# A change to a kernel

A Trainium2 kernel in raw Bass. Each change is traced through the code before it is run; then its result is given, and at the end why.

## The inputs

From the reference program:

~~~python
kernel_name = 'mk_adj_ffn_d4_adj_r2_c92a9f'
~~~

The reference program's inputs, by name, type and shape:

~~~text
x: float32 [2048, 128]
adj: int32 [2048, 2048]
L0_gnn_W: float32 [128, 128]
L0_gnn_b: float32 [128]
L0_ffn_W_in: float32 [128, 644]
L0_ffn_conv_w: float32 [384, 4]
L0_ffn_conv_b: float32 [384]
L0_ffn_dt_bias: float32 [4]
L0_ffn_A_log: float32 [4]
L0_ffn_D: float32 [4]
L0_ffn_norm_w: float32 [256]
L0_ffn_W_out: float32 [256, 128]
L0_ffn_W_lin: float32 [128, 128]
L0_ffn_b_lin: float32 [128]
L1_gnn_W1: float32 [128, 128]
L1_gnn_b1: float32 [128]
L1_gnn_W2: float32 [128, 128]
L1_gnn_b2: float32 [128]
L1_gnn_W3: float32 [128, 128]
L1_gnn_b3: float32 [128]
L1_gnn_a: float32 [2, 128]
L1_ffn_Wg: float32 [128, 8]
L1_ffn_bg: float32 [8]
L1_ffn_W1: float32 [8, 128, 256]
L1_ffn_b1: float32 [8, 256]
L1_ffn_W2: float32 [8, 256, 128]
L1_ffn_b2: float32 [8, 128]
L2_gnn_Wq: float32 [128, 128]
L2_gnn_Wk: float32 [128, 128]
L2_ffn_attention_mask: float32 [8, 1, 1, 2048]
L2_ffn_wr: float32 [128, 1]
L2_ffn_br: float32 [1]
L2_ffn_w1: float32 [128, 512]
L2_ffn_b1: float32 [512]
L2_ffn_w2: float32 [512, 128]
L2_ffn_b2: float32 [128]
L3_gnn_W: float32 [128, 128]
L3_gnn_a: float32 [256, 1]
L3_ffn_Wt: float32 [512, 128]
L3_ffn_bt: float32 [512]
L3_ffn_sl_cvx: float32 [512, 8]
L3_ffn_of_cvx: float32 [512, 8]
L3_ffn_sl_ccv: float32 [512, 8]
L3_ffn_of_ccv: float32 [512, 8]
L3_ffn_alpha: float32 [512]
L3_ffn_Wc: float32 [128, 512]
L3_ffn_bc: float32 [512]
L3_ffn_Wg: float32 [128, 512]
L3_ffn_bg: float32 [512]
L3_ffn_Wd: float32 [512, 128]
L3_ffn_bd: float32 [128]
~~~

## The kernel

This version passes the check below. Parts that the changes do not touch are left out, as marked.

~~~python
import numpy as np
import concourse.bass as bass
from concourse import mybir
from contextlib import ExitStack
F32 = mybir.dt.float32
BF16 = mybir.dt.bfloat16
I32 = mybir.dt.int32
ALU = mybir.AluOpType
ACT = mybir.ActivationFunctionType
AX = mybir.AxisListType.X
P = 128
N = 2048
D = 128
T = N // P
BLK = 512
NB = N // BLK
TB = T // NB
EPS = 1e-5
DEBUG = 0
LAYERS = 8
DIN, DST, KC, NH, HD = 256, 64, 4, 4, 64
XB = DIN + DST
# ... lines 23 to 25 left out
KSEL = N // 2 - 1
FF, PP = 512, 8
FT = FF // P
NEG = -1e30
FILL = -3.0e38
def build(nc, ins, out, dbg):
    with ExitStack() as ctx:
        def sb(name, shape, dt=F32):
            return ctx.enter_context(nc.sbuf_tensor(name, shape, dt))
        def sem(name):
            return ctx.enter_context(nc.semaphore(name))
        ps = ctx.enter_context(nc.psum_tensor("ps", [P, 8, BLK], F32))
# ... lines 38 to 59 left out
        XT = xnT[:, 4:4 + N]
        W = {}
        def weight(name, shape):
            W[name] = sb("w_" + name, shape)
            return W[name]
# ... lines 65 to 79 left out
        weight("alpha", [P, FT]); weight("Wc", [P, FF]); weight("bc", [P, FT])
        weight("Wg", [P, FF]); weight("bgt", [P, FT]); weight("Wd", [P, FT, D]); weight("bd", [P, D])
        AR = 19300
        W2E_AT = AR - HT1 * D
        arena = sb("arena", [P, AR])
        at = [0]
        def lay(*shape, dt=F32, parts=P, fresh=False, to=None):
            if fresh:
                at[0] = 0
            if to is not None:
                at[0] = to
            size = int(np.prod(shape))
            words = size if dt == F32 else (size + 1) // 2
            v = arena[0:parts, at[0]:at[0] + words]
            at[0] += words
            assert at[0] <= AR, at[0]
            if dt != F32:
                v = v.bitcast(dt)[:, 0:size]
            names = "abcd"[:len(shape)]
            if len(shape) > 1:
                v = v.rearrange(f"p ({' '.join(names)}) -> p {' '.join(names)}", **dict(zip(names, shape)))
            return v
# ... lines 102 to 110 left out
        def in_turn(eng, name, s, ins_):
            steps[name] += 1
            ins_.then_inc(s, 1)
            eng.wait_ge(s, steps[name])
        n_w = [0]
        block = ctx.enter_context(nc.Block())
        def bcast(v, n):
            return v.unsqueeze(len(v.shape)).broadcast_to(list(v.shape) + [n])
        stage_adj = lay(4, N, fresh=True).bitcast(I32)
        V0 = lay(T, D)
# ... lines 121 to 128 left out
        XS_END = at[0]
        sz = lay(T, DIN)
        lay(2 * (KC - 1))
        CT = lay(N, parts=DST)
        conv_bc = xn[:, :, :].rearrange("p t d -> p (t d)")
        BT = conv_bc[0:DST, :]
        xdt = lay(2, DIN); xdd = lay(2, DIN)
        ROWIN_AT = at[0]
        rowin = lay(2, NH, P)
        EM = lay(2, NH, P)
# ... lines 139 to 143 left out
        DI = lay(NH, P)
        MAMBA_END = at[0]
        raw = lay(2, KC - 1 + N, to=XS_END)
        conv_x = [lay(N, to=ROWIN_AT), lay(N, to=MAMBA_END)]
        conv = conv_x + [conv_bc]
        CONV_ORDER = (2, 0, 1)
        RZ = 5
        yT = lay(2, 2, P, to=0)
        wol_ps = sem("wol_ps"); wol_ready = sem("wol_ready");
        raw_ps = sem("raw_ps"); raw_read = sem("raw_read"); conv_done = sem("conv_done"); silu_done = sem("silu_done")
# ... lines 154 to 163 left out
        def attention_memory(tag, heads, dh, ring, bias_cols):
# ... lines 165 to 183 left out
            a["end"] = at[0]
            a["banks"] = 1 if 6 * w1 <= BLK else 2
            a["sets"] = 8 // (4 * a["banks"])
            a["turn"] = 1 if tag == "g1" else 2
            a.update(once)
            for s in ("v_ps", "v_ready", "row_ps", "row_ready", "xp_ready", "m1_ready", "m2_pool", "m2_dve", "m_used", "acc_read"):
# ... lines 190 to 192 left out
        assert A1["end"] <= W2E_AT, (A1["end"], W2E_AT)
        w2e = lay(HT1, D, to=W2E_AT)
        w2e_loaded = sem("w2e_loaded")
        A3 = attention_memory("g3", 1, 128, 8, 2)
        elu_m = lay(T, D, to=0)
        h3 = lay(T, D, to=T * (D + 2))
        elu_ready = sem("elu_ready"); elu_exp = sem("elu_exp")
        hT1 = lay(4, 2, BLK, fresh=True)
# ... lines 201 to 208 left out
        RE = 6
        Kt = lay(T, D, fresh=True)
        KnT = lay(N); QT = lay(N)
        Er = lay(RE, BLK)
        xn1 = lay(T, D + 1)
        qs = lay(8, T)
        sqj = lay(D)
        ab = lay(4, T)
        kq_ps = sem("kq_ps"); kq_read = sem("kq_read"); QT_ps = sem("QT_ps"); QT_ready = sem("QT_ready")
        norm_sq = sem("norm_sq"); norm_sqrt = sem("norm_sqrt"); kn_ready = sem("kn_ready")
        KnT_ps = sem("KnT_ps"); KnT_ready = sem("KnT_ready"); xn1_ready = sem("xn1_ready")
        sc_ps = sem("sc_ps"); sc_exp = sem("sc_exp"); p_ready = sem("p_ready"); p_used = sem("p_used")
        a2_read = sem("a2_read")
        wcol = lay(T, fresh=True)
        wrow = lay(N)
        junk = lay(N + P)
        rank = lay(4, T)
        sw = lay(T)
        hT2 = lay(2, H2 // P, BLK)
        w_ps = sem("w_ps"); wcol_ready = sem("wcol_ready"); wrow_ps = sem("wrow_ps"); wrow_ready = sem("wrow_ready")
        h2_ps = sem("h2_ps"); h2_ready = sem("h2_ready"); o2_ps = sem("o2_ps"); o2_read = sem("o2_read")
        GF = 32
        NG = D // GF
        xg = lay(NG, N, dt=BF16, parts=3 * GF, fresh=True)
        xp3 = lay(3, N, dt=BF16)
        res = lay(N)
        rise_m = lay(N + BLK * 2, to=NG * N // 2)
        rise0 = lay(N)
        rise1 = lay(2, N)
        oddc = lay(2, N)
        line_a = [lay(N, to=0), lay(N), lay(N)]
        line_b = [lay(N), lay(N), lay(N)]
        cvx = lay(N); ccv = lay(N); line = lay(N)
        big = mask[:, :, :].rearrange("p t n -> p (t n)").bitcast(F32)
        acc = big[:, 0:FT * N].rearrange("p (f n) -> p f n", f=FT)
        CL, G = ([big[:, FT * N + (2 * k + g) * N:FT * N + (2 * k + g + 1) * N] for k in range(2)] for g in range(2))
        xp3_ready = sem("xp3_ready"); xg_in = sem("xg_in"); sel_ready = sem("sel_ready"); rise_table = sem("rise_table")
        bias_ready = sem("bias_ready"); fill_done = sem("fill_done"); bd_added = sem("bd_added")
        diff_ps = sem("diff_ps"); odd_ps = sem("odd_ps"); even_ps = sem("even_ps"); pair_ps = sem("pair_ps")
        odd_copied = sem("odd_copied"); rise_pe = sem("rise_pe"); rise_pool = sem("rise_pool"); sum_ready = sem("sum_ready")
        single_step = sem("single_step"); pair_step = sem("pair_step"); sum_step = sem("sum_step")
        lines_table = sem("lines_table"); line_ready = sem("line_ready")
        pair_line = sem("pair_line"); pair_used = sem("pair_used")
        c_ps = sem("c_ps"); c_read = sem("c_read"); fused_ready = sem("fused_ready"); f_ps = sem("f_ps")
        x_summed = sem("x_summed"); sa_ready = sem("sa_ready")
        ld = []
        def load(eng, dst, src):
            ld.append(1)
            eng.dma_start(dst, src).then_inc(w_loaded, 16)
        small_loads = [
            ("win", "win"), ("woutT", "woutT"), ("wlin", "wlin"), ("W1n", "W1n"), ("W2n", "W2n"),
            ("wg", "wg"), ("w1e", "w1e"), ("wqT", "wqT"), ("wkT", "wkT"), ("w1m", "w1m"), ("W3WT", "W3WT"),
            ("Wc", "Wc"), ("Wg", "Wg"), ("b2r", "b2r"), ("wr", "wr"), ("w2m", "w2m"), ("Wt", "Wt"), ("Wd", "Wd"),
            ("slx", "slx"), ("ofx", "ofx"), ("slc", "slc"), ("ofc", "ofc"), ("bt", "bt"), ("alpha", "alpha"),
            ("bc", "bc"), ("bgt", "bgt"), ("b1m", "b1m"), ("b1c", "b1c"), ("nw", "nw"), ("convb", "convb"),
            ("b12", "b12"), ("a3", "a3"), ("convw", "convw")]
        row_loads = ["dtb", "alog", "Dh", "blin", "bg", "br", "b2m", "bd"]
        N_W = len(small_loads) + len(row_loads) + 1 + 4 + 1 + 1
        def dump(sp, q):
            if DEBUG and q < LAYERS:
                sp.wait_ge(x_ready, q + 1)
                sp.dma_start(dbg[q].rearrange("(t p) d -> p t d", p=P), x[:, :, :]).then_inc(dbg_done, 16)
                sp.wait_ge(dbg_done, 16 * (q + 1))
        @block.sync
        def _(sp):
# ... lines 274 to 280 left out
                load(sp, W[name][:], ins[src])
            for name in row_loads:
                load(sp, W[name][:], ins[name].partition_broadcast(P))
            load(sp, W["vbias"][:, 0:D], ins["b3"].partition_broadcast(P))
            load(sp, W["WVu"][:, 0:D], ins["W3T"])
            load(sp, W["WVu3"][:, 0:D], ins["W3W"])
            sp.wait_ge(consts, 1)
            for h in range(2):
                load(sp, W["A1"][64 * h:64 * h + 64, h:h + 1], ins["a"][h, 0:64].unsqueeze(1))
                load(sp, W["A2"][64 * h:64 * h + 64, h:h + 1], ins["a"][h, 64:128].unsqueeze(1))
            assert len(ld) == N_W, (len(ld), N_W)
            if LAYERS > 1:
                sp.wait_ge(silu_done, 1)
                sp.dma_start(CT, conv_bc[DST:2 * DST, :]).then_inc(ct_in, 16)
            dump(sp, 0)
            if LAYERS > 2:
                sp.wait_ge(x_ready, 2)
                sp.dma_start(w2e, ins["w2e"]).then_inc(w2e_loaded, 16)
            for q in range(1, 7):
                dump(sp, q)
            if LAYERS > 7:
                sp.wait_ge(xp3_ready, 1)
                for g in range(NG):
                    for k in range(3):
                        sp.dma_start(xg[k:3 * (GF - 1) + k + 1:3, g, :], xp3[g * GF:(g + 1) * GF, k, :]).then_inc(xg_in, 16)
            if LAYERS < 8:
                sp.wait_ge(x_ready, LAYERS)
                sp.dma_start(out.rearrange("(t p) d -> p t d", p=P), x[:, :, :]).then_inc(out_done, 16)
                sp.wait_ge(out_done, 16)
            else:
                for b in range(NB):
                    sp.wait_ge(x_ready, 7 + b + 1)
                    sp.dma_start(out[b * BLK:(b + 1) * BLK, :].rearrange("(t p) d -> p t d", p=P),
                                 x[:, b * TB:(b + 1) * TB, :]).then_inc(out_done, 16)
                sp.wait_ge(out_done, 16 * NB)
        @block.gpsimd
        def _(pool):
            def pin(i):
                in_turn(pool, "pool", pool_step, i)
            pin(pool.memset(W["A1"][:], 0.0))
            pool.memset(W["A2"][:], 0.0).then_inc(consts, 1)
            pin(pool.memset(ident[:], 0.0))
            pin(pool.affine_select(out=ident[:], in_=ident[:], compare_op=ALU.not_equal, fill=1.0, base=0,
                                   pattern=[[-1, P]], channel_multiplier=1))
            pin(pool.tensor_copy(identb[:], ident[:]))
            pin(pool.memset(ones[:], 1.0))
            pin(pool.affine_select(out=upper[:], in_=ones[:], compare_op=ALU.is_ge, fill=0.0, base=0,
                                   pattern=[[1, P]], channel_multiplier=-1))
            pin(pool.affine_select(out=tri[:], in_=ones[:], compare_op=ALU.is_gt, fill=0.0, base=0,
# ... lines 330 to 336 left out
            pin(pool.affine_select(out=selx[:], in_=selx[:], compare_op=ALU.is_ge, fill=0.0, base=0,
                                   pattern=[[-3, GF]], channel_multiplier=1))
            pin(pool.affine_select(out=selx[:], in_=selx[:], compare_op=ALU.is_ge, fill=0.0, base=2,
                                   pattern=[[3, GF]], channel_multiplier=-1))
            pool.tensor_tensor(seld[:], selx[:, 0:GF:2], selx[:, 1:GF:2], ALU.subtract).then_inc(sel_ready, 1)
            pool.memset(xnT[:, 0:4], 0.0).then_inc(consts, 1)
            if LAYERS > 1:
# ... lines 344 to 350 left out
                def rowin_of(c):
                    if c >= 2:
                        pool.wait_ge(row_ps, c - 1)
                    pool.tensor_tensor(rowin[:, c % 2, :, :], negtri[:].unsqueeze(1).broadcast_to([P, NH, P]),
                                       bcast(small[:, 9, c * NH:(c + 1) * NH], P), ALU.add).then_inc(rowin_ready, 1)
                rowin_of(0)
# ... lines 357 to 369 left out
            def attention(a):
                max_over_tokens(a)
                for n in range(a["heads"] * NB * T):
                    if n % 3 < 2:
                        b, jt, r = n // T % NB, n % T, n % a["ring"]
                        pool.wait_ge(a["m1_ready"], n + 1)
                        pool.tensor_tensor(a["M2"][:, r, :], mask[:, jt, b * BLK:(b + 1) * BLK], a["M1"][:, r, :],
                                           ALU.subtract).then_inc(a["m2_pool"], 1)
            def max_over_tokens(a):
                pool.wait_ge(a["smax_ready"], a["turn"])
                pool.partition_all_reduce(a["S"], a["smax"], P, bass.bass_isa.ReduceOp.max).then_inc(a["S_ready"], 1)
# ... lines 381 to 384 left out
            def tropical():
                pool.wait_ge(x_ready, 7)
                for f in range(FT):
                    pool.memset(acc[:, f, :], FILL).then_inc(fill_done, 1)
                def pair(j, slot):
                    pool.wait_ge(rise_pool, j * 2 + 1)
                    pool.tensor_tensor(rise0, rise0, oddc[:, slot, :], ALU.add).then_inc(sum_ready, 1)
                    pool.wait_ge(rise_pool, j * 2 + 2)
                    pool.tensor_tensor(rise1[:, slot, :], rise1[:, slot, :], oddc[:, slot, :], ALU.add).then_inc(sum_ready, 1)
                with pool.Fori(0, D // 4) as i:
                    for s in range(2):
                        pair(i * 2 + s, s)
                for n in range(6 * FT):
                    k = n % 3
                    pool.wait_ge(line_ready, 2 * n + 2)
                    pool.tensor_tensor(line_a[k], line_b[k], line_a[k],
                                       ALU.add if n % 6 < 3 else ALU.subtract).then_inc(pair_line, 1)
            if LAYERS > 7:
                tropical()
        @block.tensor
        def _(pe):
            mm, tr = pe.matmul, pe.transpose
            def norm_transposes(q):
                for t in range(T):
                    if t % 3 < 2:
                        pe.wait_ge(xn_ready, 11 * q + t - t // 3 + 1)
                    else:
                        pe.wait_ge(xn_act, 5 * q + t // 3 + 1)
                    i = tr(ps[:, t // 4, (t % 4) * P:(t % 4 + 1) * P], xn[:, t, :], ident[:])
                    if t % 4 == 3:
                        i.then_inc(xnT_ps, 1)
            def tok(t):
                return XT[:, t * P:(t + 1) * P]
# ... lines 418 to 425 left out
            def gather(half, i, jt):
                m = mm(ps[:, i, 0:3 * D + 1], mask[:, jt, (half * 8 + i) * P:(half * 8 + i + 1) * P],
                       XP0[:, jt, 0:3 * D + 1], start=(jt == 0), stop=(jt == T - 1))
                if jt == T - 1:
                    m.then_inc(agg_ps, 1)
# ... lines 431 to 482 left out
                def rows(c):
                    pe.wait_ge(rowin_ready, c + 1)
                    if c >= 2:
                        pe.wait_ge(M_ready, c - 1)
                    for h in range(NH):
                        i = tr(ps[:, c % 2, h * P:(h + 1) * P], rowin[:, c % 2, h, :], ident[:])
                    i.then_inc(row_ps, 1)
                    mm(ps[:, 2 + c % 2, 0:P], BT[:, c * P:(c + 1) * P], CT[:, c * P:(c + 1) * P],
                       start=True, stop=True).then_inc(G_ps, 1)
# ... lines 492 to 529 left out
            def attention(a, q, wv, nv):
                heads, w1, ring = a["heads"], a["w1"], a["ring"]
                pe.wait_ge(x_ready, q)
                if q == 2:
                    for k, (w, av) in enumerate((("W1n", "A1"), ("W2n", "A2"))):
                        mm(ps[:, 4, 2 * k:2 * k + 2], W[w][:], W[av][:], start=True, stop=True, skip_group_check=True)
                        i = mm(ps[:, 4, 4 + 2 * k:6 + 2 * k], W["b12"][:, k:k + 1].broadcast_to([P, P]), W[av][:],
                               start=True, stop=True, skip_group_check=True)
                else:
                    i = mm(ps[:, 4, 0:2], W["W3WT"][:], W["a3"][:], start=True, stop=True)
                i.then_inc(a["u_ps"], 1)
                norm_transposes(q)
                pe.wait_ge(xnT_ready, NB * (q + 1))
                pe.wait_ge(a["u_ready"], a["turn"])
                for t in range(T):
                    if t >= 4:
                        pe.wait_ge(a["v_ready"], t - 3)
                    mm(ps[:, 4 + t % 4, 0:nv], tok(t), wv[:], start=True, stop=True).then_inc(a["v_ps"], 1)
                pe.wait_ge(a["v_ready"], T)
                for h in range(heads):
                    if h:
                        pe.wait_ge(a["row_ready"], NB * h)
                    for t in range(T):
                        i = tr(ps[:, t // 4, (t % 4) * P:(t % 4 + 1) * P],
                               a["VS"][:, t, D + h:D + h + 1].broadcast_to([P, P]), ident[:])
                        if t % 4 == 3:
                            i.then_inc(a["row_ps"], 1)
                pe.wait_ge(a["row_ready"], NB * heads)
                n = 0
                for k in range(heads * NB):
                    h = k // NB
                    if k >= a["sets"]:
                        pe.wait_ge(a["acc_read"], k - a["sets"] + 1)
                    if k % NB == 0:
                        pe.wait_ge(a["xp_ready"], h + 1)
                    for jt in range(T):
                        if n % 3 < 2:
                            pe.wait_ge(a["m2_pool"], n - n // 3 + 1)
                        else:
                            pe.wait_ge(a["m2_dve"], n // 3 + 1)
                        for i in range(4):
                            for s, M in enumerate((a["M1"], a["M2"])):
                                bank = (k % a["sets"]) * 4 * a["banks"] + i * a["banks"] + (s if a["banks"] == 2 else 0)
                                col = s * 3 * w1 if a["banks"] == 1 else 0
                                m = mm(ps[:, bank, col:col + 3 * w1], M[:, n % ring, i * P:(i + 1) * P],
                                       a["XP"][h][:, jt, s, :, :].rearrange("p k c -> p (k c)"),
                                       start=(jt == 0 and (s == 0 or a["banks"] == 2)), stop=(jt == T - 1), skip_group_check=True)
                        m.then_inc(a["m_used"], 1)
                        n += 1
# ... lines 579 to 587 left out
                def up(u):
                    b, e = units[u]
                    for k in range(2):
                        n = 2 * u + k
                        if n >= 4:
                            pe.wait_ge(h1_ready, n - 3)
                        mm(ps[:, n % 4, :], W["w1e"][:, (2 * e + k) * P:(2 * e + k + 1) * P],
                           XT[:, b * BLK:(b + 1) * BLK], start=True, stop=True).then_inc(h1_ps, 1)
# ... lines 596 to 649 left out
                def score(n):
                    b, jt = items[n]
                    if n >= 2:
                        pe.wait_ge(sc_exp, n - 1)
                    mm(ps[:, n % 2, :], QT[:, jt * P:(jt + 1) * P], KnT[:, b * BLK:(b + 1) * BLK],
                       start=True, stop=True).then_inc(sc_ps, 1)
                def apply(n):
                    b, jt = items[n]
                    pe.wait_ge(p_ready, n + 1)
                    if jt == 0 and b:
                        pe.wait_ge(a2_read, b)
                    for i in range(4):
                        m = mm(ps[:, 2 + i, 0:D + 1], Er[:, n % RE, i * P:(i + 1) * P], xn1[:, jt, :],
                               start=(jt == 0), stop=(jt == T - 1))
                    m.then_inc(p_used, 1)
# ... lines 665 to 672 left out
            def depths():
# ... lines 674 to 679 left out
                for t in range(T):
                    i = tr(ps[:, t // 4, (t % 4) * P:(t % 4 + 1) * P], wcol[:, t:t + 1].broadcast_to([P, P]), ident[:])
                    if t % 4 == 3:
                        i.then_inc(wrow_ps, 1)
                pe.wait_ge(wrow_ready, NB)
                HTILES = H2 // P
                def up(b):
                    for k in range(HTILES):
                        n = b * HTILES + k
                        if n >= 4:
                            pe.wait_ge(h2_ready, n - 3)
                        mm(ps[:, n % 4, :], W["w1m"][:, k * P:(k + 1) * P], XT[:, b * BLK:(b + 1) * BLK],
                           start=True, stop=True).then_inc(h2_ps, 1)
                def down(b):
                    pe.wait_ge(h2_ready, (b + 1) * HTILES)
                    for i in range(4):
                        t = 4 * b + i
                        if t >= 4:
                            pe.wait_ge(o2_read, t - 3)
                        for k in range(HTILES):
                            m = mm(ps[:, 4 + t % 4, 0:D], hT2[:, b % 2, k, i * P:(i + 1) * P], W["w2m"][:, k, :],
                                   start=(k == 0), stop=(k == HTILES - 1))
                        m.then_inc(o2_ps, 1)
                up(0)
                for b in range(NB):
                    if b + 1 < NB:
                        up(b + 1)
                    down(b)
            if LAYERS > 5:
                depths()
            if LAYERS > 6:
                attention(A3, 6, W["WVu3"], D + 2)
            def tropical():
                norm_transposes(7)
                pe.wait_ge(xg_in, 16 * 3 * NG)
                pe.wait_ge(sel_ready, 1)
                def spread(bank, sel, g, half, stop=True):
                    for b in range(2):
                        c = half * 2 + b
                        m = mm(ps[:, bank + b, :], sel.broadcast_to([3 * GF, P]), xg[:, g, c * BLK:(c + 1) * BLK],
                               start=True, stop=stop)
                    return m
                def add(bank, src):
                    for b in range(2):
                        m = mm(ps[:, bank + b, :], ident[:], src[:, b * BLK:(b + 1) * BLK], start=False, stop=True)
                    return m
                def pair(j, i, g, first=False):
                    even, odd, diff = selx[:, bass.ds(i * 2, 1)], selx[:, bass.ds(i * 2 + 1, 1)], seld[:, bass.ds(i, 1)]
                    if not first:
                        pe.wait_ge(pair_step, j * 3 - 1)
                    spread(4, odd, g, 0).then_inc(odd_ps, 1)
                    if not first:
                        pe.wait_ge(pair_step, j * 3)
                    spread(6, odd, g, 1).then_inc(odd_ps, 1)
                    if not first:
                        pe.wait_ge(rise_pool, j * 2)
                    spread(0, diff, g, 0).then_inc(diff_ps, 1)
                    spread(2, diff, g, 1).then_inc(diff_ps, 1)
                    pe.wait_ge(odd_copied, j * 2 + 1)
                    spread(4, even, g, 0).then_inc(even_ps, 1)
                    pe.wait_ge(odd_copied, j * 2 + 2)
                    spread(6, odd, g, 0, stop=False)
                    pe.wait_ge(rise_pe, j * 3 + 1)
                    add(6, rise_m[:, 0:N // 2]).then_inc(pair_ps, 1)
                    pe.wait_ge(single_step, j * 2 + 1)
                    spread(4, odd, g, 1, stop=False)
                    pe.wait_ge(rise_pe, j * 3 + 2)
                    add(4, rise_m[:, N // 2:N]).then_inc(pair_ps, 1)
                    pe.wait_ge(pair_step, j * 3 + 1)
                    spread(6, odd, g, 1, stop=False)
                    pe.wait_ge(rise_pe, j * 3 + 3)
                    add(6, rise_m[:, N:]).then_inc(pair_ps, 1)
                for g in range(NG):
                    if g == 0:
                        pair(0, 0, 0, first=True)
                    with pe.Fori(int(g == 0), GF // 2) as i:
                        pair(i + g * (GF // 2), i, g)
                def classical(h):
                    f, g = divmod(h, 2)
                    w = ("Wc", "Wg")[(f + g) % 2]
                    for b in range(NB):
                        if h:
                            pe.wait_ge(c_read, (h - 1) * NB + b + 1)
                        mm(ps[:, b, :], W[w][:, f * P:(f + 1) * P], XT[:, b * BLK:(b + 1) * BLK],
                           start=True, stop=True).then_inc(c_ps, 1)
                def down(n, parts):
                    for b in range(NB):
                        if n:
                            pe.wait_ge(x_summed, n)
                        for t in range(b * TB, (b + 1) * TB):
                            for k, (a, w) in enumerate(parts):
                                m = mm(ps[:, 4 + b, (t % TB) * D:(t % TB + 1) * D], a[:, t * P:(t + 1) * P], W["Wd"][:, w, :],
                                       start=(k == 0), stop=(k == len(parts) - 1))
                        m.then_inc(f_ps, 1)
                pe.wait_ge(rise_pool, D)
                classical(0)
                classical(1)
                pe.wait_ge(c_read, 2 * NB)
                pe.wait_ge(pair_step, 3 * D // 2)
                down(0, [(CL[0], 0)])
                ahead = 2
                for f in range(FT):
                    while ahead < min(2 * f + 6, 2 * FT):
                        classical(ahead)
                        ahead += 1
                    pe.wait_ge(fused_ready, f + 1)
                    if f + 1 < FT:
                        pe.wait_ge(c_read, 2 * (f + 2) * NB)
                        down(f + 1, [(acc[:, f, :], f), (CL[(f + 1) % 2], f + 1)])
                    else:
                        down(f + 1, [(acc[:, f, :], f)])
            if LAYERS > 7:
                tropical()
        @block.scalar
        def _(act):
            A = act.activation
            def ain(i):
                in_turn(act, "act", act_step, i)
            for jt in range(4):
                act.dma_start(stage_adj[:, jt, :], ins["adjT"][jt * P:(jt + 1) * P, :]).then_inc(adj_in[jt], 16)
            def norm(q):
                act.wait_ge(var_ready, q + 1)
                A(lnv[:, 1, :], lnv[:, 0, :], ACT.Sqrt).then_inc(sqrt_ready, 1)
                act.wait_ge(shift_ready, q + 1)
                for t in range(2, T, 3):
                    A(xn[:, t, :], x[:, t, :], ACT.Identity, bias=lnv[:, 3, t:t + 1], scale=lnv[:, 2, t:t + 1]).then_inc(xn_act, 1)
                for b in range(NB):
                    act.wait_ge(xnT_ps, NB * q + b + 1)
                    A(XT[:, b * BLK:(b + 1) * BLK], ps[:, b, :], ACT.Copy).then_inc(xnT_ready, 1)
# ... lines 809 to 819 left out
                def conv_input(u):
                    m = CONV_ORDER[u]
                    if u == 2:
                        act.wait_ge(conv_done, 1)
                    for b in range(NB):
                        act.wait_ge(raw_ps, u * NB + b + 1)
                        A(raw[:, u % 2, KC - 1 + b * BLK:KC - 1 + (b + 1) * BLK], ps[:, 4 * (u % 2) + b, :], ACT.Copy)
                        A(conv[m][:, b * BLK:(b + 1) * BLK], ps[:, 4 * (u % 2) + b, :], ACT.Identity,
                          bias=W["convb"][:, m:m + 1], scale=W["convw"][:, m, KC - 1:KC]).then_inc(raw_read, 1)
# ... lines 829 to 866 left out
            def attention(a, q):
                norm(q)
                act.wait_ge(a["arg_ready"], a["turn"])
                A(a["ex"].rearrange("p k h t -> p (k h t)"), a["arg"].rearrange("p k h t -> p (k h t)"), ACT.Exp).then_inc(a["ex_ready"], 1)
                for h in range(a["heads"]):
                    for b in range(NB):
                        act.wait_ge(a["row_ps"], h * NB + b + 1)
                        A(a["row"][h][:, b * BLK:(b + 1) * BLK], ps[:, b, :], ACT.Copy).then_inc(a["row_ready"], 1)
# ... lines 875 to 910 left out
            def depths():
                norm(5)
                for b in range(NB):
                    act.wait_ge(wrow_ps, b + 1)
                    A(wrow[:, b * BLK:(b + 1) * BLK], ps[:, b, :], ACT.Copy).then_inc(wrow_ready, 1)
                for n in range(NB * (H2 // P)):
                    b, k = divmod(n, H2 // P)
                    act.wait_ge(h2_ps, n + 1)
                    if b >= 2 and k == 0:
                        act.wait_ge(o2_ps, 4 * (b - 1))
                    A(hT2[:, b % 2, k, :], ps[:, n % 4, :], ACT.Gelu_apprx_tanh, bias=W["b1m"][:, k:k + 1]).then_inc(h2_ready, 1)
# ... lines 922 to 927 left out
            def tropical():
                norm(7)
                A(sa[:, 0, :], W["alpha"][:], ACT.Sigmoid).then_inc(sa_ready, 1)
                act.wait_ge(rise_table, 1)
                def pair(j, slot, before=2):
                    A(bias[:, slot, :], rise[:, bass.ds(j, 1), :].rearrange("p o k -> p (o k)"), ACT.Copy).then_inc(bias_ready, 1)
                    if before > 1:
                        act.wait_ge(sum_ready, j * 2 - 2)
                    for n in range(2):
                        h = slice(n * N // 2, (n + 1) * N // 2)
                        act.wait_ge(odd_ps, j * 2 + (n + 1))
                        A(oddc[:, slot, h], ps_wide[:, 1, h], ACT.Copy).then_inc(odd_copied, 1)
                    act.wait_ge(bias_ready, j + 1)
                    for n, (f, half) in enumerate(((2, 0), (2, 1), (3, 1))):
                        if n < 2:
                            act.wait_ge(diff_ps, j * 2 + (n + 1))
                        A(rise_m[:, n * N // 2:(n + 1) * N // 2], ps_wide[:, 0, half * N // 2:(half + 1) * N // 2], ACT.Relu,
                          bias=bias[:, slot, f:f + 1]).then_inc(rise_pe, 1)
                    if before:
                        act.wait_ge(sum_step, j * 2 - 1)
                    A(rise0, ps_wide[:, 0, :], ACT.Relu, bias=bias[:, slot, 0:1]).then_inc(rise_pool, 1)
                    A(rise1[:, slot, :], ps_wide[:, 0, :], ACT.Relu, bias=bias[:, slot, 1:2]).then_inc(rise_pool, 1)
                pair(0, 0, before=0)
                pair(1, 1, before=1)
                with act.Fori(1, D // 4) as i:
                    for s in range(2):
                        pair(i * 2 + s, s)
                def classical(h):
                    f, g = divmod(h, 2)
                    dst, fn, b0 = ((CL, ACT.Gelu, "bc"), (G, ACT.Sigmoid, "bgt"))[(f + g) % 2]
                    for b in range(NB):
                        act.wait_ge(c_ps, h * NB + b + 1)
                        A(dst[f % 2][:, b * BLK:(b + 1) * BLK], ps[:, b, :], fn, bias=W[b0][:, f:f + 1]).then_inc(c_read, 1)
                classical(0)
                classical(1)
                act.wait_ge(lines_table, 4)
                act.wait_ge(sum_step, D)
                act.wait_ge(pair_step, 3 * D // 2)
                act.wait_ge(single_step, D)
                for f in range(FT):
                    for k in range(6):
                        n, side, q = 6 * f + k, k // 3, k % 3
                        of = (2 * q + 1, 2 * q)[side]
                        if k == 3 and f + 1 < FT:
                            if f:
                                act.wait_ge(fused_ready, f)
                                act.wait_ge(f_ps, NB * f)
                            classical(2 * f + 2)
                        if k == 4 and f + 1 < FT:
                            classical(2 * f + 3)
                        if n >= 3:
                            act.wait_ge(pair_used, n - 2)
                        A(line_a[n % 3], acc[:, f, :], ACT.Relu, bias=doffs[:, side, f, q:q + 1],
                          scale=dslope[:, side, f, q:q + 1]).then_inc(line_ready, 1)
                        A(line_b[n % 3], acc[:, f, :], ACT.Identity, bias=offs[:, side, f, of:of + 1],
                          scale=W[("slx", "slc")[side]][:, f, of:of + 1]).then_inc(line_ready, 1)
# ... lines 984 to 986 left out
        def _(dve):
            V = nc.vector
            def din(i):
                in_turn(dve, "dve", dve_step, i)
            def newton_rsqrt(v, s, r, tmp):
                din(V.reciprocal(r, s))
                din(V.tensor_tensor(tmp, v, r, ALU.mult))
                din(V.tensor_tensor(tmp, tmp, s, ALU.add))
                din(V.tensor_scalar(tmp, tmp, 0.5, None, ALU.mult))
                din(V.reciprocal(r, tmp))
            counted = set()
            def moments(tiles):
                for t in tiles:
                    i = V.bn_stats(stats[:, t, :], x[:, t, :])
                    counted.add(t)
                return i
# ... lines 1003 to 1019 left out
            def cast(jt):
                dve.wait_ge(adj_in[jt % 4], 16 * (jt // 4 + 1))
                V.tensor_scalar(mask[:, jt, :], stage_adj[:, jt % 4, :], 1.0, None, ALU.is_equal).then_inc(mask_ready, 1)
# ... lines 1023 to 1036 left out
            for t in range(T):
# ... lines 1038 to 1045 left out
                i = V.scalar_tensor_tensor(x[:, t, :], R0[:, t % 8, :], rdeg[:, t:t + 1], x[:, t, :], ALU.mult, ALU.add)
                i.then_inc(agg_read if t < T - 1 else x_ready, 1)
            dve.wait_ge(x_ready, 1)
            dve.wait_ge(w_loaded, 16 * N_W)
            def mamba():
# ... lines 1051 to 1055 left out
                def convolve(u):
                    m = CONV_ORDER[u]
                    dve.wait_ge(raw_read, (u + 1) * NB)
                    for k in range(KC - 1):
                        i = V.scalar_tensor_tensor(conv[m], raw[:, u % 2, k:k + N], W["convw"][:, m, k:k + 1], conv[m],
                                                   ALU.mult, ALU.add)
                        if k < KC - 2:
                            din(i)
                    i.then_inc(conv_done, 1)
                def h4(u):
                    return u.rearrange("p (c h) -> p c h", h=NH)
                dve.wait_ge(dt_ps, 1)
                V.tensor_tensor(h4(v[0]), h4(ps[:, 5, 0:T * NH]), W["dtb"][:].unsqueeze(1).broadcast_to([P, T, NH]), ALU.add).then_inc(dt_read, 1)
                dve.wait_ge(dt_read, 1)
                din(V.tensor_scalar(v[1], v[0], -1.0, None, ALU.mult))
# ... lines 1071 to 1098 left out
                def weigh(c):
                    dve.wait_ge(E_ready, c + 1)
                    dve.wait_ge(G_ps, c + 1)
                    V.tensor_tensor(EM[:, c % 2, :, :], EM[:, c % 2, :, :],
                                    ps[:, 2 + c % 2, 0:P].unsqueeze(1).broadcast_to([P, NH, P]), ALU.mult).then_inc(M_ready, 1)
                weigh(0)
                hq = "p (h q) -> p h q"
# ... lines 1106 to 1128 left out
                for c in range(T):
# ... lines 1130 to 1133 left out
                    V.scalar_tensor_tensor(x[:, c, :], ps[:, 2 + c % 2, 0:D], k[:, 3 * T + c:3 * T + c + 1], x[:, c, :],
                                           ALU.mult, ALU.add).then_inc(mo_read if c < T - 1 else x_ready, 1)
                dve.wait_ge(x_ready, 2)
            if LAYERS > 1:
                mamba()
            def attention(a, q, nv):
# ... lines 1140 to 1170 left out
                def values(h):
                    Fv, XP = a["Fv"], a["XP"][h]
                    for k in range(2):
                        V.tensor_tensor(Fv[:, :, k, 0:dh], VS[:, :, h * dh:(h + 1) * dh], bcast(ex[:, k, h, :], dh), ALU.mult)
                        i = V.tensor_copy(Fv[:, :, k, dh:w1], ex[:, k, h, :].unsqueeze(2))
                    din(i)
                    din(V.tensor_copy(XP[:, :, :, 0, :], Fv))
                    din(V.tensor_tensor(Fv, Fv, XP[:, :, :, 0, :], ALU.subtract))
                    din(V.tensor_copy(XP[:, :, :, 1, :], Fv))
                    V.tensor_tensor(XP[:, :, :, 2, :], Fv, XP[:, :, :, 1, :], ALU.subtract).then_inc(a["xp_ready"], 1)
                    dve.wait_ge(a["xp_ready"], h + 1)
                values(0)
                def masks(k, jt):
                    h, b = divmod(k, NB)
                    n = k * T + jt
                    if jt == 0:
                        dve.wait_ge(a["row_ready"], NB * h + b + 1)
                    if n >= ring:
                        dve.wait_ge(a["m_used"], n - ring + 1)
                    mk = mask[:, jt, b * BLK:(b + 1) * BLK]
                    V.scalar_tensor_tensor(a["M1"][:, n % ring, :], a["row"][h][:, b * BLK:(b + 1) * BLK],
                                           a["thr"][:, h, jt:jt + 1], mk, ALU.is_ge, ALU.mult).then_inc(a["m1_ready"], 1)
                    if n and n % 3 == 0:
                        other(n - 1)
                def other(n):
                    b, jt = n // T % NB, n % T
                    dve.wait_ge(a["m1_ready"], n + 1)
                    V.tensor_tensor(a["M2"][:, n % ring, :], mask[:, jt, b * BLK:(b + 1) * BLK], a["M1"][:, n % ring, :],
                                    ALU.subtract).then_inc(a["m2_dve"], 1)
                def evacuate(k):
# ... lines 1201 to 1216 left out
                    if q == 6:
                        m = V.tensor_tensor(h3[:, 4 * b:4 * b + 4, :], a["num"][:, :, 0:dh], bcast(a["rd"], dh), ALU.mult)
                        din(m)
                    else:
                        din(V.tensor_tensor(a["num"][:, :, 0:dh], a["num"][:, :, 0:dh], bcast(a["rd"], dh), ALU.mult))
                        xv = x[:, 4 * b:4 * b + 4, h * dh:(h + 1) * dh]
# ... lines 1223 to 1236 left out
            def experts():
# ... lines 1238 to 1241 left out
                din(V.tensor_tensor(gates[:, :, 0:E1], ps[:, 4, 0:T * E1].rearrange("p (t e) -> p t e", e=E1),
                                    W["bg"][:].unsqueeze(1).broadcast_to([P, T, E1]), ALU.add))
                for t in range(T):
                    i = V.max(emask[:, t, :], gates[:, t, 0:E1])
# ... lines 1246 to 1253 left out
                for u in range(NB * E1):
# ... lines 1255 to 1263 left out
                    for i in range(4):
                        m = V.scalar_tensor_tensor(x[:, 4 * b + i, :], ps[:, 4 + u % 2, i * D:(i + 1) * D],
                                                   emask[:, 4 * b + i, e:e + 1], x[:, 4 * b + i, :], ALU.mult, ALU.add)
                    m.then_inc(o1_read if u < NB * E1 - 1 else x_ready, 1)
                    dve.wait_ge(*((o1_read, n) if u < NB * E1 - 1 else (x_ready, 4)))
                    if e == E1 - 1 and b < NB - 1:
                        moments(range(4 * b, 4 * b + 4))
            if LAYERS > 3:
                experts()
            def cosine():
# ... lines 1274 to 1297 left out
                def evacuate(b):
                    dve.wait_ge(p_used, T * (b + 1))
                    for i in range(4):
                        m = V.reciprocal(ab[:, 2, 4 * b + i:4 * b + i + 1], ps[:, 2 + i, D:D + 1])
                    din(m)
                    din(V.tensor_tensor(ab[:, 2, 4 * b:4 * b + 4], ab[:, 2, 4 * b:4 * b + 4], ab[:, 0, 4 * b:4 * b + 4], ALU.mult))
                    for i in range(4):
                        t = 4 * b + i
                        m = V.scalar_tensor_tensor(x[:, t, :], ps[:, 2 + i, 0:D], ab[:, 2, t:t + 1], x[:, t, :], ALU.mult, ALU.add)
                    m.then_inc(a2_read if b < NB - 1 else x_ready, 1)
                for n in range(NB * T):
                    b, jt = divmod(n, T)
# ... lines 1310 to 1320 left out
            def depths():
# ... lines 1322 to 1340 left out
                for t in range(T):
                    dve.wait_ge(o2_ps, t + 1)
                    din(V.tensor_tensor(junk[:, 0:D], ps[:, 4 + t % 4, 0:D], W["b2m"][:], ALU.add))
                    V.scalar_tensor_tensor(x[:, t, :], junk[:, 0:D], sw[:, t:t + 1], x[:, t, :], ALU.mult,
                                           ALU.add).then_inc(o2_read if t < T - 1 else x_ready, 1)
                    if t < T - 1:
                        dve.wait_ge(o2_read, t + 1)
                        moments([t])
                dve.wait_ge(x_ready, 6)
            if LAYERS > 5:
                depths()
            def elu():
                V.tensor_scalar(elu_m, h3, 0.0, None, ALU.min).then_inc(elu_ready, 1)
                din(V.scalar_tensor_tensor(x[:, :, :], h3, 0.0, x[:, :, :], ALU.max, ALU.add))
                dve.wait_ge(elu_exp, 1)
                V.scalar_tensor_tensor(x[:, :, :], elu_m, -1.0, x[:, :, :], ALU.add, ALU.add).then_inc(x_ready, 1)
                dve.wait_ge(x_ready, 7)
            if LAYERS > 6:
                attention(A3, 6, D + 2)
                elu()
            def tropical():
                norm(7)
                dve.wait_ge(xnT_ready, 8 * NB)
                din(V.tensor_copy(xp3[:, 0, :], XT))
                din(V.tensor_tensor(res, XT, xp3[:, 0, :], ALU.subtract))
                din(V.tensor_copy(xp3[:, 1, :], res))
                V.tensor_tensor(xp3[:, 2, :], res, xp3[:, 1, :], ALU.subtract).then_inc(xp3_ready, 1)
                V.tensor_tensor(rise[:].rearrange("p j f -> p f j"), W["Wt"][:, :, 0:D:2], W["Wt"][:, :, 1:D:2],
                                ALU.subtract).then_inc(rise_table, 1)
                dve.wait_ge(xn_ready, 8 * 11)
                dve.wait_ge(xn_act, 8 * 5)
                V.tensor_tensor(x[:, :, :], x[:, :, :], W["bd"][:].unsqueeze(1).broadcast_to([P, T, D]),
                                ALU.add).then_inc(bd_added, 1)
                for side, sl in enumerate((W["slx"], W["slc"])):
                    i = V.tensor_tensor(offs[:, side], sl[:], bcast(W["bt"][:], PP), ALU.mult)
                din(i)
                for side, of in enumerate((W["ofx"], W["ofc"])):
                    i = V.tensor_tensor(offs[:, side], offs[:, side], of[:], ALU.add)
                din(i)
                for side, sl in enumerate((W["slx"], W["slc"])):
                    V.tensor_tensor(dslope[:, side], sl[:, :, 0:PP:2], sl[:, :, 1:PP:2], ALU.subtract).then_inc(lines_table, 1)
                V.tensor_tensor(doffs[:], offs[:, :, :, 0:PP:2], offs[:, :, :, 1:PP:2], ALU.subtract).then_inc(lines_table, 1)
                dve.wait_ge(sa_ready, 1)
                V.tensor_scalar(sa[:, 1, :], sa[:, 0, :], -1.0, 1.0, ALU.mult, ALU.add).then_inc(lines_table, 1)
                lo, hi = slice(0, N // 2), slice(N // 2, N)
                dve.wait_ge(fill_done, FT)
                def step(f, cols, src, feature):
                    return V.scalar_tensor_tensor(acc[:, f, cols], src, W["Wt"][:, f, bass.ds(feature, 1)],
                                                  acc[:, f, cols], ALU.add, ALU.max)
                def last_sum(j, slot, f, second=False):
                    dve.wait_ge(sum_ready, j * 2 + (f + 1))
                    if second:
                        dve.wait_ge(sum_step, j * 2 + (f - 1))
                    step(f, slice(0, N), rise1[:, slot, :] if f else rise0, j * 2 + 1).then_inc(sum_step, 1)
                def pair(j, slot, before=2):
                    dve.wait_ge(even_ps, j + 1)
                    if before:
                        dve.wait_ge(single_step, j * 2)
                    step(3, lo, ps_wide[:, 1, lo], j * 2).then_inc(single_step, 1)
                    if before:
                        last_sum(j - 1, 1 - slot, 0, second=before > 1)
                    dve.wait_ge(pair_ps, j * 3 + 1)
                    if before:
                        dve.wait_ge(pair_step, j * 3 - 2)
                    step(2, lo, ps_wide[:, 1, hi], j * 2 + 1).then_inc(pair_step, 1)
                    dve.wait_ge(single_step, j * 2 + 1)
                    step(3, lo, oddc[:, slot, lo], j * 2 + 1).then_inc(single_step, 1)
                    dve.wait_ge(pair_ps, j * 3 + 2)
                    if before:
                        dve.wait_ge(pair_step, j * 3 - 1)
                    step(2, hi, ps_wide[:, 1, lo], j * 2 + 1).then_inc(pair_step, 1)
                    dve.wait_ge(pair_ps, j * 3 + 3)
                    if before:
                        dve.wait_ge(pair_step, j * 3)
                    step(3, hi, ps_wide[:, 1, hi], j * 2 + 1).then_inc(pair_step, 1)
                    if before:
                        last_sum(j - 1, 1 - slot, 1, second=before > 1)
# ... lines 1418 to 1428 left out
                def take(dst, op):
                    nonlocal used
                    dve.wait_ge(pair_line, used + 1)
                    V.tensor_tensor(dst, dst, line_a[used % 3], op).then_inc(pair_used, 1)
                    used += 1
                    dve.wait_ge(pair_used, used)
                def own_line(dst, side, f, p):
                    din(V.tensor_scalar(dst, acc[:, f, :], W[("slx", "slc")[side]][:, f, p:p + 1],
                                        offs[:, side, f, p:p + 1], ALU.mult, ALU.add))
                def add_out(f):
                    dve.wait_ge(f_ps, NB * (f + 1))
                    V.tensor_tensor(x[:, :, :], x[:, :, :], ps[:, 4:8, :].rearrange("p b (t d) -> p (b t) d", t=TB),
                                    ALU.add).then_inc(x_summed, 1)
                    dve.wait_ge(x_summed, f + 1)
                for f in range(FT):
                    if f:
                        dve.wait_ge(fused_ready, f)
# ... lines 1446 to 1457 left out
                for b in range(NB):
                    dve.wait_ge(f_ps, NB * FT + b + 1)
                    V.tensor_tensor(x[:, b * TB:(b + 1) * TB, :], x[:, b * TB:(b + 1) * TB, :],
                                    ps[:, 4 + b, :].rearrange("p (t d) -> p t d", t=TB), ALU.add).then_inc(x_ready, 1)
            if LAYERS > 7:
                tropical()
def layout(i):
    def tiles(w):
        return w.reshape(-1, P, w.shape[-1]).transpose(1, 0, 2)
    def cols(v):
        return v.reshape(-1, P).T
    win = i["L0_ffn_W_in"]
    order = np.concatenate([win[:, 0:DIN], win[:, 2 * DIN + 2 * DST:], win[:, DIN:2 * DIN + 2 * DST]], axis=1)
    return {
# ... lines 1472 to 1488 left out
        "alpha": cols(i["L3_ffn_alpha"]), "Wc": i["L3_ffn_Wc"], "bc": cols(i["L3_ffn_bc"]),
        "Wg": i["L3_ffn_Wg"], "bgt": cols(i["L3_ffn_bg"]), "Wd": tiles(i["L3_ffn_Wd"]), "bd": i["L3_ffn_bd"],
    }
def kernel(**inputs):
# ... lines 1493 to 1496 left out
    for name, a in layout({k: np.asarray(v) for k, v in inputs.items()}).items():
        a = np.ascontiguousarray(a)
        arrays[f"in_{name}"] = a
        aps[name] = nc.dram_tensor(f"in_{name}", a.shape, mybir.dt.from_np(a.dtype), kind="ExternalInput").ap()
    out = nc.dram_tensor("out_dram", (N, D), F32, kind="ExternalOutput").ap()
    dbg = nc.dram_tensor("dbg_dram", (8, N, D), F32, kind="ExternalOutput").ap() if DEBUG else None
# ... lines 1503 to 1506 left out
~~~

## The check

Each version is built for the chip and then run in the instruction-level simulator with its race detector on. The run must end, and the outputs must be finite and agree with the reference within bounds. A version can fail by a data race, a semaphore race, a deadlock, NaN or inf, wrong values, a read of memory that it has not written, or a refusal by the build. The simulator fills memory that was never written with NaN and refuses most reads of bytes that still belong to an earlier tile.

## Change 1, to the kernel above

~~~diff
--- before.py
+++ after.py
@@ -232,8 +232,7 @@
         xg = lay(NG, N, dt=BF16, parts=3 * GF, fresh=True)
         xp3 = lay(3, N, dt=BF16)
         res = lay(N)
-        rise_m = lay(N + BLK * 2, to=NG * N // 2)
-        rise0 = lay(N)
+        rise0 = res
         rise1 = lay(2, N)
         oddc = lay(2, N)
         line_a = [lay(N, to=0), lay(N), lay(N)]
@@ -241,9 +240,10 @@
         cvx = lay(N); ccv = lay(N); line = lay(N)
         big = mask[:, :, :].rearrange("p t n -> p (t n)").bitcast(F32)
         acc = big[:, 0:FT * N].rearrange("p (f n) -> p f n", f=FT)
+        rise_m = big[:, FT * N:FT * N + 3 * N // 2]
         CL, G = ([big[:, FT * N + (2 * k + g) * N:FT * N + (2 * k + g + 1) * N] for k in range(2)] for g in range(2))
         xp3_ready = sem("xp3_ready"); xg_in = sem("xg_in"); sel_ready = sem("sel_ready"); rise_table = sem("rise_table")
-        bias_ready = sem("bias_ready"); fill_done = sem("fill_done"); bd_added = sem("bd_added")
+        bias_ready = sem("bias_ready"); fill_done = sem("fill_done"); xg_first = sem("xg_first")
         diff_ps = sem("diff_ps"); odd_ps = sem("odd_ps"); even_ps = sem("even_ps"); pair_ps = sem("pair_ps")
         odd_copied = sem("odd_copied"); rise_pe = sem("rise_pe"); rise_pool = sem("rise_pool"); sum_ready = sem("sum_ready")
         single_step = sem("single_step"); pair_step = sem("pair_step"); sum_step = sem("sum_step")
@@ -302,7 +302,7 @@
                 sp.wait_ge(xp3_ready, 1)
                 for g in range(NG):
                     for k in range(3):
-                        sp.dma_start(xg[k:3 * (GF - 1) + k + 1:3, g, :], xp3[g * GF:(g + 1) * GF, k, :]).then_inc(xg_in, 16)
+                        sp.dma_start(xg[k:3 * (GF - 1) + k + 1:3, g, :], xp3[g * GF:(g + 1) * GF, k, :]).then_inc(xg_in if g else xg_first, 16)
             if LAYERS < 8:
                 sp.wait_ge(x_ready, LAYERS)
                 sp.dma_start(out.rearrange("(t p) d -> p t d", p=P), x[:, :, :]).then_inc(out_done, 16)
@@ -711,7 +711,6 @@
                 attention(A3, 6, W["WVu3"], D + 2)
             def tropical():
                 norm_transposes(7)
-                pe.wait_ge(xg_in, 16 * 3 * NG)
                 pe.wait_ge(sel_ready, 1)
                 def spread(bank, sel, g, half, stop=True):
                     for b in range(2):
@@ -751,7 +750,10 @@
                     add(6, rise_m[:, N:]).then_inc(pair_ps, 1)
                 for g in range(NG):
                     if g == 0:
+                        pe.wait_ge(xg_first, 16 * 3)
                         pair(0, 0, 0, first=True)
+                    elif g == 1:
+                        pe.wait_ge(xg_in, 16 * 3 * (NG - 1))
                     with pe.Fori(int(g == 0), GF // 2) as i:
                         pair(i + g * (GF // 2), i, g)
                 def classical(h):
@@ -1369,8 +1371,7 @@
                                 ALU.subtract).then_inc(rise_table, 1)
                 dve.wait_ge(xn_ready, 8 * 11)
                 dve.wait_ge(xn_act, 8 * 5)
-                V.tensor_tensor(x[:, :, :], x[:, :, :], W["bd"][:].unsqueeze(1).broadcast_to([P, T, D]),
-                                ALU.add).then_inc(bd_added, 1)
+                din(V.tensor_tensor(x[:, :, :], x[:, :, :], W["bd"][:].unsqueeze(1).broadcast_to([P, T, D]), ALU.add))
                 for side, sl in enumerate((W["slx"], W["slc"])):
                     i = V.tensor_tensor(offs[:, side], sl[:], bcast(W["bt"][:], PP), ALU.mult)
                 din(i)
~~~

### Trace

1. The diff in order.
   - Hunk 1: `rise_m` and `rise0` leave the arena list, and `rise0 = res`.
   - Hunk 2: `rise_m = big[:, FT * N:FT * N + 3 * N // 2]`, in the bytes of `mask`. Semaphore `bd_added` goes and `xg_first` arrives.
   - Hunk 3: the spreading DMAs of g = 0 increment `xg_first`, the others `xg_in`.
   - Hunk 4: the PE wait on all of `xg_in` goes.
   - Hunk 5: PE waits for `xg_first` at 48 before pair 0, and for `xg_in` at 16·3·3 before group 1.
   - Hunk 6: the add of `bd` to `x` is now closed by `din`.

2. Arena offsets, in 4-byte words, with N = 2048 and NG = D // GF = 4. `xg` takes 4·2048/2 = 4096 words, so 0 to 4096. `xp3` takes 3·2048/2 = 3072, so 4096 to 7168. `res` is 7168 to 9216. The old `rise_m` began at `NG * N // 2` = 4096 with 3072 words, exactly over `xp3`, and the old `rise0` followed at 7168, exactly over `res`. In the new text the cursor after `res` is 9216, so `rise1` is 9216 to 13312 and `oddc` 13312 to 17408, as earlier. The alias `rise0 = res` therefore moves no byte. Only `rise_m` moves.

3. New place of `rise_m`. `big` holds mask's T·N 16-bit values as 8N words (`CL` and `G` reach FT·N + 4N = 8N with FT = 4). `rise_m` is words 4N to 5.5N. `CL[0]` is 4N to 5N and `G[0]` is 5N to 6N, so it lies over `CL[0]` and the first half of `G[0]`. `acc` is 0 to 4N and is disjoint. Its three slices of 1024 words reach 3072, matching 3·N/2. Operands are fp32 SBUF, read by matmul with an fp32 `ident`, as before.

4. Does any reader of `mask` remain when ACT first writes `rise_m`? ACT passes `act.wait_ge(rise_table, 1)`. DVE raises that after `dve.wait_ge(x_ready, 7)`. The last mask readers are DVE's `masks` and `other`, and Pool's `tensor_tensor(a["M2"]...)`. Pool's reads increment `m2_pool`. PE waits for each one's count before the matmul of that n, and the sums go to DVE through the evacuation ahead of `x_ready` 7. Some evacuation lines are left out, but the add to `x` needs those sums. Pool's memset of `acc` already overwrote mask bytes after `x_ready` 7. This suspicion is closed by `dve.wait_ge(x_ready, 7)`.

5. Does ACT's later write of `CL[0]` run into a PE read of `rise_m`? `classical(0)` on PE follows all 64 pairs and `pe.wait_ge(rise_pool, D)`. ACT writes `CL[0]` only after `act.wait_ge(c_ps, h * NB + b + 1)`. The Trainium skill's TensorE page says matmuls start and complete in program order, so a `c_ps` increment follows every `add(..., rise_m...)`. The write-after-write between ACT's own `rise_m` and `CL[0]` goes through `rise_pe`, PE and `c_ps`. For `G[0]`, h = 1 gives (0 + 1) % 2 = 1, hence `G`, under the same wait. Closed by the `c_ps` wait.

6. Reuse of `rise_m` between pairs. For j = 1, slice 0 waits `diff_ps` ≥ 3, and slices 1 and 2 follow `diff_ps` ≥ 4. PE issues those spreads after the adds of pair 0. For j = 63 the values are 127 and 128, with the same order. The new address leaves this chain intact.

7. Semaphore split. Group 0 has three DMAs: 3·16 = 48 on `xg_first`. Groups 1 to 3 have nine: 144 on `xg_in`. PE waits for 48 and for 16·3·(4 − 1) = 144. Both are the full totals. The DMA page of the Trainium skill warns that a partial count with several DMAs in flight does not tell which landed; neither wait is partial. `elif g == 1` stands outside the `Fori`, so it runs once, before the first read of `xg[:, 1, ...]`. Groups 2 and 3 are later on PE and need nothing more. The group 0 loop, trips 1 to 15, reads only `xg[:, 0, ...]`, bytes that no later DMA writes.

8. DMAs of groups 1 to 3 may now read `xp3` while pairs run. Who writes words 4096 to 7168 in that time? `rise_m` no longer does. `rise0` is 7168 upward, and `rise1` and `oddc` are above that. The next owners are `line_a[2]` (4096 to 6144) and `line_b[0]` (6144 to 8192), written by ACT after `pair_step` reaches 3·D/2 = 192. That count needs the pairs of group 3, hence PE past 144 on `xg_in`. The same chain covers `line_a[0]` and `line_a[1]` over `xg`. No overlap in time is left.

9. Does dropping the full `xg_in` wait lose some other order? It also ordered PE behind `xnT_ready`: banks 0 to 3 were read by ACT's copies into `XT`, and pair 0 writes them in `spread(0, diff, ...)`. The chain remains: `xg_first` comes from DMAs behind `xp3_ready`, which DVE raises after `dve.wait_ge(xnT_ready, 8 * NB)`. Banks 4 to 7 were evacuated before `x_ready` 7. The `sel_ready` wait stays.

10. `rise0` over `res`: the last read of `res` is the subtract that raises `xp3_ready`. ACT writes `rise0` in pair 0 after `diff_ps` 2, which is behind `xg_first`, so behind `xp3_ready`. The first read by Pool follows `rise_pool` ≥ 1. Ordered by that path, whatever the group.

11. `bd_added`: no printed line waits on it, and its increment is gone together with its declaration. `norm`, `tropical` and others are partly left out; whether a line there names it cannot be told, and none is assumed. The new `din` increments `dve_step` and waits on it at once, outside any loop, so the Python count stays true. The later reads of `x` in `add_out` stay ordered behind it. One semaphore leaves and one arrives, so the total does not grow.

12. Deadlock question: SP issues all twelve DMAs after `xp3_ready` without waiting between them. DVE's `din` waits only on its own add. PE reaching 144 depends on nothing that PE delays. No cycle arises.

13. Weighing: no fault is found in the printed lines. The riskiest new access is ACT's write of `rise_m` into mask bytes that later become `CL[0]` and `G[0]`; it is closed in front by `rise_table` behind `x_ready` 7 and behind by `c_ps`. The forecast is that the version should pass, the residue being an unseen use of `bd_added`.

Verdict before the run: it passes the check (chance of passing: 90 in 100).

### Result

The version passed the check.

## Why change 1 passed

A near version failed with a data race:

~~~text
RaceCondition: Single-core race (core 0)
WRITE(arena) without proper synchronization with prior op READ(arena) that updates xg_in to 16, but this WRITE only waited on xg_in >= 0. The prior op is SDMA packets on HWDGE queue of SP (qSPDynamicHW) engines 0,1,2,3,4,5,6,7,8,9,10,11,12,13,14,15 (#68 on engine 0).
Prior Instruction I-136 :  SP DMACopy out=[dt.bfloat16@arena_set+2048:[[115800, 32], [1, 2048]]] in=[dt.bfloat16@arena_set+1243392:[[38600, 32], [1, 2048]]] queue=qSPDynamicHW mode=Copy oob_is_err=True cce_op=AluOpType.bypass single_packet=False ant_dge_precooked=False  update:S[xg_in]+=16
[cut]
~~~

From that version to this one:

~~~diff
--- before.py
+++ after.py
@@ -233,6 +233,5 @@
         xp3 = lay(3, N, dt=BF16)
         res = lay(N)
-        rise_m = lay(N + BLK * 2, to=NG * N // 2)
-        rise0 = lay(N)
+        rise0 = res
         rise1 = lay(2, N)
         oddc = lay(2, N)
@@ -242,4 +241,5 @@
         big = mask[:, :, :].rearrange("p t n -> p (t n)").bitcast(F32)
         acc = big[:, 0:FT * N].rearrange("p (f n) -> p f n", f=FT)
+        rise_m = big[:, FT * N:FT * N + 3 * N // 2]
         CL, G = ([big[:, FT * N + (2 * k + g) * N:FT * N + (2 * k + g + 1) * N] for k in range(2)] for g in range(2))
         xp3_ready = sem("xp3_ready"); xg_in = sem("xg_in"); sel_ready = sem("sel_ready"); rise_table = sem("rise_table")
~~~

The place where this could most easily break is the source `xp3`. PE now starts pair 0 once `xg_first` reaches 48, while the nine DMAs of groups 1 to 3 may still be reading `xp3`, words 4096 to 7168 of the arena.

The near version shows it. It kept `rise_m = lay(N + BLK * 2, to=NG * N // 2)`, whose 3072 words are exactly those. In the message, I-136 reads from 1243392. Taken in bf16 elements, with a row of 38600, that is partition 32, element 8192, which is word 4096: group 1, k = 0. The writer is cut. It is likely ACT's first `rise_m` slice, words 4096 to 5120, which had waited on `xg_in >= 0` only.

In the kernel before the change, `pe.wait_ge(xg_in, 16 * 3 * NG)` stood ahead of every pair, and ACT's `diff_ps` wait passed that order on.

This version is kept right by `rise_m = big[:, FT * N:FT * N + 3 * N // 2]`. Its words, 4N to 5.5N of `mask`, are past their last reader behind `rise_table`, and `CL[0]` and `G[0]` are written over them only after `c_ps`. `rise0 = res` keeps the old address.

The deciding rule is in the code and the message: a write must be ordered after a DMA's read of the same bytes, here by that DMA's semaphore.

On a chip. No chip run of this version is shown, and a pass in the simulator leaves that open.

The trace in hindsight. The forecast was right. Step 8 decided it: it asked who writes words 4096 to 7168 while the later DMAs read them, found that `rise_m` no longer does, and tied the next owners, `line_a[2]` and `line_b[0]`, to `pair_step` 192, behind PE's wait of 144. Steps 3 to 5 closed the new place of `rise_m`. Recounted against the code, one detail of step 9 is off: `spread(0, diff, g, 0)` writes banks 0 and 1 only, and `spread(2, diff, g, 1)` writes banks 2 and 3. Both stand behind the `xg_first` wait, so the order it argues holds. The result settles step 11's open doubt: no unseen line that was built names `bd_added`. Steps 4 and 9 leaned partly on left-out evacuation lines, and the run raised nothing there.

To carry over. When a full wait on a set of DMAs is split so that compute starts on the first group, check every buffer laid over the DMAs' source, not only their destination, for a write that the old full wait had held back.
